# Sync queue: context loads, key transposes and QKV code loads issued from one unrolled loop in place of a hardware loop

A Trainium2 kernel in raw Bass, reviewed for correctness before it was run.

## The reference

~~~python
import numpy as np
import jax
import jax.numpy as jnp
def _softmax(x, axis=-1):
    return jax.nn.softmax(x, axis=axis)
def _gelu(x):
    return jax.nn.gelu(x, approximate=True)
def _silu(x):
    return jax.nn.silu(x)
def _sigmoid(x):
    return jax.nn.sigmoid(x)
def _layernorm(x, axis=-1, eps=1e-05):
    m = jnp.mean(x, axis=axis, keepdims=True)
    v = jnp.var(x, axis=axis, keepdims=True)
    return (x - m) / jnp.sqrt(v + eps)
def _scatter_add(tgt, idx, src, axis=0):
    return tgt.at[idx].add(src)
def _segment_sum(src, seg, n):
    return jax.ops.segment_sum(src, seg, n)
kernel_name = 'mk_perceiver_d1_seqx_r8_8704a6'
def setup_inputs(seed: int=0):
    np.random.seed(seed)
    _w = jnp.asarray
    def _rec_inputs():
        import jax
        import jax.numpy as jnp
        _rk = jax.random.key(seed)
        x = -0.0003929 + 0.9999 * jax.random.normal(jax.random.fold_in(_rk, 1), (1, 64, 256), jnp.float32)
        _lenS = 64 - jax.random.randint(jax.random.fold_in(_rk, 7), (1,), 0, max(1, 64 // 4) + 1, jnp.int32)
        _lenS2 = 6272 - jax.random.randint(jax.random.fold_in(_rk, 8), (1,), 0, max(1, 6272 // 4) + 1, jnp.int32)
        _ctx_2048P = jax.random.normal(jax.random.fold_in(_rk, 11), (1, 16, 256), jnp.float32)
        _ctx_2048c = jax.random.dirichlet(jax.random.fold_in(_rk, 511), 0.3 * jnp.ones((16,), jnp.float32), (1, 6272))
        _ctx_2048t = jnp.einsum('bsk,bkd->bsd', _ctx_2048c, _ctx_2048P)
        _ctx_2048t = _ctx_2048t * jax.lax.rsqrt(jnp.mean(jnp.square(_ctx_2048t)) + 1e-12) * 0.953939
        ctx_2048 = -0.000514642 + 1.00011 * (_ctx_2048t + 0.3 * jax.random.normal(jax.random.fold_in(_rk, 611), (1, 6272, 256), jnp.float32))
        return (x, ctx_2048)
    x, ctx_2048 = _rec_inputs()
    def _L0_xattn_setup():
        import jax, jax.numpy as jnp
        import numpy as np
        DIM = 256
        NHEADS = 32
        HEAD_DIM = DIM // NHEADS
        EPS = 1e-06
        def _rmsnorm(t):
            return t * jax.lax.rsqrt(jnp.mean(t * t, axis=-1, keepdims=True) + EPS)
        key = jax.random.key(seed)
        kx, kc, kq, kk, kv = jax.random.split(key, 5)
        x = jax.random.normal(kx, (2, 512, DIM), dtype=jnp.float32)
        context = jax.random.normal(kc, (2, 64, DIM), dtype=jnp.float32)
        std = 0.02
        Wq = jax.random.normal(kq, (DIM, DIM), dtype=jnp.float32) * std
        Wk = jax.random.normal(kk, (DIM, DIM), dtype=jnp.float32) * std
        Wv = jax.random.normal(kv, (DIM, DIM), dtype=jnp.float32) * std
        return {'x': x, 'context': context, 'Wq': Wq, 'Wk': Wk, 'Wv': Wv}
    _L0_xattn_all = _L0_xattn_setup()
    _L0_xattn_in = {k: v for k, v in _L0_xattn_all.items() if k in ('Wq', 'Wk', 'Wv')}
    del _L0_xattn_all
    def _L0_attn_setup():
        import jax, jax.numpy as jnp
        import numpy as np
        BLOCK = 32
        NUM_HEADS = 16
        HEAD_DIM = 128
        FP4_GRID = jnp.array([0.0, 0.5, 1.0, 1.5, 2.0, 3.0, 4.0, 6.0], dtype=jnp.float32)
        def quantize_to_mxfp4(w, block_size=BLOCK):
            D, F = w.shape
            blocks = w.reshape(D // block_size, block_size, F)
            amax = jnp.max(jnp.abs(blocks), axis=1)
            e = jnp.floor(jnp.log2(jnp.maximum(amax, 1e-12) / 6.0))
            scale = jnp.exp2(e)
            v = blocks / scale[:, None, :]
            idx = jnp.argmin(jnp.abs(jnp.abs(v)[..., None] - FP4_GRID), axis=-1)
            codes = jnp.sign(v) * FP4_GRID[idx]
            return (codes.reshape(D, F).astype(jnp.float32), scale.astype(jnp.float32))
        def _mxfp4_matmul(x, codes, scales, block_size=BLOCK):
            w = codes * jnp.repeat(scales, block_size, axis=0)
            return x @ w
        key = jax.random.key(seed)
        ks = jax.random.split(key, 9)
        B, S, D = (2, 256, 256)
        feat = NUM_HEADS * HEAD_DIM
        x = jax.random.normal(ks[0], (B, S, D), dtype=jnp.float32)
        def make_w(k, din, dout):
            w = jax.random.normal(k, (din, dout), dtype=jnp.float32) * (1.0 / np.sqrt(din))
            return quantize_to_mxfp4(w, BLOCK)
        wq_codes, wq_scales = make_w(ks[1], D, feat)
        wk_codes, wk_scales = make_w(ks[2], D, feat)
        wv_codes, wv_scales = make_w(ks[3], D, feat)
        wo_codes, wo_scales = make_w(ks[4], feat, D)
        bq = jnp.zeros((feat,), jnp.float32)
        bk = jnp.zeros((feat,), jnp.float32)
        bv = jnp.zeros((feat,), jnp.float32)
        bo = jnp.zeros((D,), jnp.float32)
        return {'x': x, 'wq_codes': wq_codes, 'wq_scales': wq_scales, 'bq': bq, 'wk_codes': wk_codes, 'wk_scales': wk_scales, 'bk': bk, 'wv_codes': wv_codes, 'wv_scales': wv_scales, 'bv': bv, 'wo_codes': wo_codes, 'wo_scales': wo_scales, 'bo': bo}
    _L0_attn_all = _L0_attn_setup()
    _L0_attn_in = {k: v for k, v in _L0_attn_all.items() if k in ('wq_codes', 'wq_scales', 'bq', 'wk_codes', 'wk_scales', 'bk', 'wv_codes', 'wv_scales', 'bv', 'wo_codes', 'wo_scales', 'bo')}
    del _L0_attn_all
    def _L0_ffn_setup():
        import jax, jax.numpy as jnp
        import numpy as np
        TOPK = 2
        N_EXPERTS = 8
        ROUTE_SCALE = 1.0
        key = jax.random.key(seed)
        ks = jax.random.split(key, 7)
        B, T, C = (4, 256, 256)
        H = 176
        HS = 352
        E = N_EXPERTS
        s = 0.02
        return {'x': jax.random.normal(ks[0], (B, T, C), jnp.float32), 'gate_w': jax.random.normal(ks[1], (E, C), jnp.float32) * s, 'gate_bias': jnp.zeros((E,), jnp.float32), 'shared_gw': jax.random.normal(ks[2], (2 * HS, C), jnp.float32) * s, 'shared_dw': jax.random.normal(ks[3], (C, HS), jnp.float32) * s, 'up_w': jax.random.normal(ks[4], (E, 2 * H, C), jnp.float32) * s, 'down_w': jax.random.normal(ks[5], (E, C, H), jnp.float32) * s}
    _L0_ffn_all = _L0_ffn_setup()
    _L0_ffn_in = {k: v for k, v in _L0_ffn_all.items() if k in ('gate_w', 'gate_bias', 'shared_gw', 'shared_dw', 'up_w', 'down_w')}
    del _L0_ffn_all
    return {'x': x, 'ctx_2048': ctx_2048, 'L0_xattn_Wq': _L0_xattn_in['Wq'], 'L0_xattn_Wk': _L0_xattn_in['Wk'], 'L0_xattn_Wv': _L0_xattn_in['Wv'], 'L0_attn_wq_codes': _L0_attn_in['wq_codes'], 'L0_attn_wq_scales': _L0_attn_in['wq_scales'], 'L0_attn_bq': _L0_attn_in['bq'], 'L0_attn_wk_codes': _L0_attn_in['wk_codes'], 'L0_attn_wk_scales': _L0_attn_in['wk_scales'], 'L0_attn_bk': _L0_attn_in['bk'], 'L0_attn_wv_codes': _L0_attn_in['wv_codes'], 'L0_attn_wv_scales': _L0_attn_in['wv_scales'], 'L0_attn_bv': _L0_attn_in['bv'], 'L0_attn_wo_codes': _L0_attn_in['wo_codes'], 'L0_attn_wo_scales': _L0_attn_in['wo_scales'], 'L0_attn_bo': _L0_attn_in['bo'], 'L0_ffn_gate_w': _L0_ffn_in['gate_w'], 'L0_ffn_gate_bias': _L0_ffn_in['gate_bias'], 'L0_ffn_shared_gw': _L0_ffn_in['shared_gw'], 'L0_ffn_shared_dw': _L0_ffn_in['shared_dw'], 'L0_ffn_up_w': _L0_ffn_in['up_w'], 'L0_ffn_down_w': _L0_ffn_in['down_w']}
def reference(x, ctx_2048, L0_xattn_Wq, L0_xattn_Wk, L0_xattn_Wv, L0_attn_wq_codes, L0_attn_wq_scales, L0_attn_bq, L0_attn_wk_codes, L0_attn_wk_scales, L0_attn_bk, L0_attn_wv_codes, L0_attn_wv_scales, L0_attn_bv, L0_attn_wo_codes, L0_attn_wo_scales, L0_attn_bo, L0_ffn_gate_w, L0_ffn_gate_bias, L0_ffn_shared_gw, L0_ffn_shared_dw, L0_ffn_up_w, L0_ffn_down_w):
    import jax
    import jax.numpy as jnp
    def _L0_xattn_ref(x, context, Wq, Wk, Wv):
        import jax, jax.numpy as jnp
        import numpy as np
        DIM = 256
        NHEADS = 32
        HEAD_DIM = DIM // NHEADS
        EPS = 1e-06
        def _rmsnorm(t):
            return t * jax.lax.rsqrt(jnp.mean(t * t, axis=-1, keepdims=True) + EPS)
        b, n, _ = x.shape
        m = context.shape[1]
        q = x @ Wq.T
        k_raw = context @ Wk.T
        v_raw = context @ Wv.T
        q = q.reshape(b, n, NHEADS, HEAD_DIM).transpose(0, 2, 1, 3)
        kv = jnp.concatenate([k_raw, v_raw], axis=-1)
        kv = kv.reshape(b, m, NHEADS, HEAD_DIM, 2)
        k = kv[..., 0].transpose(0, 2, 1, 3)
        v = kv[..., 1].transpose(0, 2, 1, 3)
        q = _rmsnorm(q)
        k = _rmsnorm(k)
        scale = HEAD_DIM ** (-0.5)
        scores = jnp.einsum('bhnd,bhmd->bhnm', q, k) * scale
        attn = jax.nn.softmax(scores, axis=-1)
        out = jnp.einsum('bhnm,bhmd->bhnd', attn, v)
        return out.transpose(0, 2, 1, 3).reshape(b, n, NHEADS * HEAD_DIM)
    def _L0_attn_ref(x, wq_codes, wq_scales, bq, wk_codes, wk_scales, bk, wv_codes, wv_scales, bv, wo_codes, wo_scales, bo):
        import jax, jax.numpy as jnp
        import numpy as np
        BLOCK = 32
        NUM_HEADS = 16
        HEAD_DIM = 128
        FP4_GRID = jnp.array([0.0, 0.5, 1.0, 1.5, 2.0, 3.0, 4.0, 6.0], dtype=jnp.float32)
        def quantize_to_mxfp4(w, block_size=BLOCK):
            D, F = w.shape
            blocks = w.reshape(D // block_size, block_size, F)
            amax = jnp.max(jnp.abs(blocks), axis=1)
            e = jnp.floor(jnp.log2(jnp.maximum(amax, 1e-12) / 6.0))
            scale = jnp.exp2(e)
            v = blocks / scale[:, None, :]
            idx = jnp.argmin(jnp.abs(jnp.abs(v)[..., None] - FP4_GRID), axis=-1)
            codes = jnp.sign(v) * FP4_GRID[idx]
            return (codes.reshape(D, F).astype(jnp.float32), scale.astype(jnp.float32))
        def _mxfp4_matmul(x, codes, scales, block_size=BLOCK):
            w = codes * jnp.repeat(scales, block_size, axis=0)
            return x @ w
        B, S, D = x.shape
        q = _mxfp4_matmul(x, wq_codes, wq_scales) + bq
        k = _mxfp4_matmul(x, wk_codes, wk_scales) + bk
        v = _mxfp4_matmul(x, wv_codes, wv_scales) + bv
        q = q.reshape(B, S, NUM_HEADS, HEAD_DIM)
        k = k.reshape(B, S, NUM_HEADS, HEAD_DIM)
        v = v.reshape(B, S, NUM_HEADS, HEAD_DIM)
        scores = jnp.einsum('bqhd,bkhd->bhqk', q, k) / jnp.sqrt(jnp.float32(HEAD_DIM))
        attn = jax.nn.softmax(scores, axis=-1)
        out = jnp.einsum('bhqk,bkhd->bqhd', attn, v).reshape(B, S, NUM_HEADS * HEAD_DIM)
        return _mxfp4_matmul(out, wo_codes, wo_scales) + bo
    def _L0_ffn_ref(x, gate_w, gate_bias, shared_gw, shared_dw, up_w, down_w):
        import jax, jax.numpy as jnp
        import numpy as np
        TOPK = 2
        N_EXPERTS = 8
        ROUTE_SCALE = 1.0
        B, T, C = x.shape
        xf = x.reshape(-1, C)
        yg = xf @ shared_gw.T
        y, g = jnp.split(yg, 2, axis=-1)
        shared = jax.nn.silu(g) * y @ shared_dw.T
        scores = jax.nn.sigmoid(xf @ gate_w.T)
        _, topk_idx = jax.lax.top_k(scores + gate_bias, TOPK)
        w = jnp.take_along_axis(scores, topk_idx, axis=-1)
        w = w / jnp.sum(w, axis=-1, keepdims=True) * ROUTE_SCALE
        out = jnp.zeros_like(xf)
        for e in range(N_EXPERTS):
            we = jnp.sum(jnp.where(topk_idx == e, w, 0.0), axis=-1)
            gu = xf @ up_w[e].T
            g_e, u_e = jnp.split(gu, 2, axis=-1)
            h = jax.nn.silu(g_e) * u_e
            out = out + h @ down_w[e].T * we[:, None]
        return (shared + out).reshape(B, T, C)
    x = x + _L0_xattn_ref(_layernorm(x, axis=-1), ctx_2048, L0_xattn_Wq, L0_xattn_Wk, L0_xattn_Wv)
    x = x + _L0_attn_ref(_layernorm(x, axis=-1), L0_attn_wq_codes, L0_attn_wq_scales, L0_attn_bq, L0_attn_wk_codes, L0_attn_wk_scales, L0_attn_bk, L0_attn_wv_codes, L0_attn_wv_scales, L0_attn_bv, L0_attn_wo_codes, L0_attn_wo_scales, L0_attn_bo)
    x = x + _L0_ffn_ref(_layernorm(x, axis=-1), L0_ffn_gate_w, L0_ffn_gate_bias, L0_ffn_shared_gw, L0_ffn_shared_dw, L0_ffn_up_w, L0_ffn_down_w)
    return x
_drawn_inputs = setup_inputs
def setup_inputs(seed=0):
    import zlib
    import numpy as np
    out = dict(_drawn_inputs(seed))
    spreads = {'L0_attn_bq': (0.0, 0.68),
     'L0_attn_bk': (0.0, 0.8),
     'L0_attn_bv': (0.0, 0.1),
     'L0_attn_bo': (0.0, 0.1),
     'L0_ffn_gate_bias': (0.0, 0.8)}
    factors = {'L0_ffn_gate_w': 8.0,
     'L0_ffn_shared_gw': 2.971,
     'L0_ffn_shared_dw': 3.065,
     'L0_ffn_up_w': 6.077,
     'L0_ffn_down_w': 6.018}
    for name, (base, spread) in spreads.items():
        noise = np.random.default_rng([zlib.crc32(name.encode()), seed]).standard_normal(out[name].shape)
        drawn = base * np.exp(spread * noise) if base else spread * noise
        out[name] = jnp.asarray(drawn.astype(out[name].dtype))
    for name, factor in factors.items():
        out[name] = (out[name] * factor).astype(out[name].dtype)
    return out
~~~

## The kernel before

This version passed the check below.

Parts that the change does not touch are left out, as marked.

~~~python
from contextlib import ExitStack
import concourse.bass as bass
from concourse import mybir
F32 = mybir.dt.float32
F32R = mybir.dt.float32r
F16 = mybir.dt.float16
U32 = mybir.dt.uint32
ACT = mybir.ActivationFunctionType
ALU = mybir.AluOpType
AX_X = mybir.AxisListType.X
P = 128
N = 64
D = 256
DC = D // P
M = 6272
T = M // P
XH, XD = 32, 8
PAIRS = XH // 2
TERMS = 3
ROWS = TERMS * XD
KC = XH * ROWS // P
HPC = 6
VW = 2 * XD + 1
CT = 32
CG = P // CT
HALF = N * XH // 2
SH, SD = 16, 128
GH = 4
G = SH // GH
FEAT = SH * SD
QB = 32
WS = 1024
SLOTS = 7
NSL = DC * FEAT // WS
NQKV = 3 * NSL
E, TOPK, H, HS = 8, 2, 176, 352
HC = H // 2
U = 4
PROJ, KV, TR, PV = 4, 3, 2, -1
FIRST, LAST = -(PROJ + 1), T - PV
LOOP0 = 1 - PV
ITERS = (T - PROJ - 1 - LOOP0) // U
LOOP1 = LOOP0 + ITERS * U
LAG = 5
LN_EPS, RMS_EPS = 1e-5, 1e-6
class Tile:
    def __init__(self, i, c):
        self.i, self.c = i, c
    def ahead(self, k):
        return Tile(self.i, self.c + k)
    def exists(self):
        return self.i is not None or 0 <= self.c < T
    def slot(self, n):
        return self.c % n
    def count(self, per=1, plus=0):
        at = per * self.c + plus
        if self.i is None:
            return at if at > 0 else None
        return self.i * (U * per) + at
    def landed(self):
        n = (self.c // 4 + 1) * 16
        return n if self.i is None else self.i * (16 * U // 4) + n
    def number(self):
        return self.c if self.i is None else self.i * U + self.c
def steps(engine, body, after):
    for c in range(FIRST, LOOP0):
        body(Tile(None, c))
        if c in after:
            after[c]()
    with engine.Fori(0, ITERS) as i:
        for j in range(U):
            body(Tile(i, LOOP0 + j))
    for c in range(LOOP1, LAST + 1):
        body(Tile(None, c))
def wait(engine, semaphore, count):
    if count is not None:
        engine.wait_ge(semaphore, count)
def perceiver(nc, x, ctx_t, xwq, xwkv, codes, scales, qkv_bias, bo, gate_w, gate_bias,
              shared_gw, shared_dw, up_w, down_w, eye, expert_ids, chunk_heads, out):
    with ExitStack() as stack:
        def sb(name, shape, dt=F32):
            return stack.enter_context(nc.sbuf_tensor(name, shape, dt))
        def sem(name):
            return stack.enter_context(nc.semaphore(name))
        once = {}
        def ready(name):
            if name not in once:
                once[name] = sem(name)
            return once[name]
        ident = sb("ident", [P, P])
        ident16 = sb("ident16", [P, P], F16)
        iota = sb("iota", [N, E])
        eps_ln = sb("eps_ln", [P, 1])
        eps_rms = sb("eps_rms", [P, 1])
        x_sb = sb("x_sb", [N, D])
        wq_sb = sb("wq_sb", [P, DC, D])
        wkv_f = sb("wkv_f", [P, DC, 2 * D])
        wkv_hi = sb("wkv_hi", [P, DC, 2 * D], F32R)
        wkv_lo = sb("wkv_lo", [P, DC, 2 * D], F32R)
        w_all = sb("w_all", [P, 4 * NSL, WS])
        s_ring = sb("s_ring", [P, 2, WS])
        bias_t = sb("bias_t", [SD, 3, SH])
        bo_sb = sb("bo_sb", [N, D])
        gate_sb = sb("gate_sb", [P, DC, E])
        gb_sb = sb("gb_sb", [N, E])
        sgw_sb = sb("sgw_sb", [P, DC, 2 * HS])
        sdw_sb = sb("sdw_sb", [P, 3, D])
        up_sb = sb("up_sb", [P, DC, E, 2 * H])
        dn_sb = sb("dn_sb", [HC, E, 2, D])
        ctx_f = sb("ctx_f", [P, 4, DC, P])
        ctx_hi = sb("ctx_hi", [P, 2, DC, P], F32R)
        ctx_lo = sb("ctx_lo", [P, 2, DC, P], F32R)
        kv_sb = sb("kv_sb", [P, 2, 2 * D])
        k_sq = sb("k_sq", [P, 2, D])
        k_ss = sb("k_ss", [P, 2, XH])
        k_ln = sb("k_ln", [P, 2, XH])
        k_r = sb("k_r", [P, 2, XH])
        k_n = sb("k_n", [P, 2, D])
        k12_room = sb("k12_room", [P, max(2 * WS, 2 * XH * ROWS)], F16)
        k12 = k12_room[:, 0:2 * XH * ROWS].rearrange("p (s h a d) -> p s h a d", s=2, h=XH, a=TERMS)
        v_flat = sb("v_flat", [P, 4 * PAIRS * VW])
        v_sb = v_flat[:].rearrange("p (s r v) -> p s r v", s=4, r=PAIRS)
        kT_room = sb("kT_room", [P, max(2 * WS, 4 * KC * P)], F16)
        kT = kT_room[:, 0:4 * KC * P].rearrange("p (s c m) -> p s c m", s=4, c=KC)
        q_blk = sb("q_blk", [P, KC, HPC, N], F16)
        blk_mask = sb("blk_mask", [P, KC, HPC])
        zeros = sb("zeros", [P, 512], F16)
        room = sb("room", [P, 6 * HALF])
        probs = room[:, 0:4 * HALF].rearrange("p (s h n) -> p s h n", s=2, h=2)
        tok_v = room[0:N, 0:FEAT]
        h_sb = sb("h_sb", [N, D])
        hT = sb("hT", [P, DC, N])
        bn = sb("bn", [N, 6])
        mv = sb("mv", [N, 2])
        rs = sb("rs", [N, 4])
        q_f = sb("q_f", [N, D])
        q_sq = sb("q_sq", [N, D])
        q_ss = sb("q_ss", [N, 3, XH])
        q_n = sb("q_n", [N, D])
        q_parts = sb("q_parts", [N, XH, TERMS, XD], F16)
        o_sb = sb("o_sb", [P, CG * P])
        o_den = sb("o_den", [N, 2, PAIRS])
        o_cat = sb("o_cat", [N, PAIRS, 2, XD])
        x1 = sb("x1", [N, D])
        x1b, x2 = q_f, q_sq
        qT = wkv_f[:].rearrange("p c (h n) -> p (c h) n", n=N)
        oT = wq_sb[:].rearrange("p c (h n) -> p (c h) n", n=N)
        s_slots = [s_ring[:, 0], s_ring[:, 1],
                   v_flat[:, 0:WS]]
        s_slots += [room[:, FEAT + k * WS:FEAT + (k + 1) * WS] for k in range(SLOTS - 3)]
        wo_s_slots = [k12_room[:, 0:2 * WS].bitcast(F32), kT_room[:, 0:2 * WS].bitcast(F32)]
        kTs = ctx_f[:].rearrange("p s c (h n) -> p (s c h) n", n=N)
        s_p = kv_sb[0:N].rearrange("p s (h n) -> p (s h) n", n=N)
        pT = q_blk[0:N].rearrange("p c h n -> p (c h n)").bitcast(F32).rearrange(
            "p (h n) -> p h n", n=N)[:, 0:SH]
        s_max = sb("s_max", [N, SH])
        s_sum = sb("s_sum", [N, SH])
        s_inv = sb("s_inv", [N, SH])
        g_sc = sb("g_sc", [N, E])
        g_sel = sb("g_sel", [N, E])
        g_top = sb("g_top", [N, E])
        g_idx = sb("g_idx", [N, E], U32)
        g_idf = sb("g_idf", [N, E])
        g_m1 = sb("g_m1", [N, E])
        g_m = sb("g_m", [N, E])
        g_w = sb("g_w", [N, E])
        g_sum = sb("g_sum", [N, 2])
        g_we = sb("g_we", [N, E])
        cuts = [0]
        for size in (2 * HS, 2 * HS, HS, E * H, 2 * E * N, 3 * N):
            cuts.append(cuts[-1] + size)
        sig, act_g, h_sh, h_ex, heT, hsT = (room[:, a:b] for a, b in zip(cuts, cuts[1:]))
        sig = sig[0:N].rearrange("p (s n) -> p s n", s=2)
        act_g = act_g[0:N].rearrange("p (s n) -> p s n", s=2)
        h_sh = h_sh[0:N]
        h_ex = h_ex[0:N].rearrange("p (e n) -> p e n", e=E)
        heT = heT[0:HC].rearrange("p (k n) -> p k n", n=N)
        hsT = hsT.rearrange("p (c n) -> p c n", n=N)
        ps = stack.enter_context(nc.psum_tensor("ps", [P, 8, 512], F32))
        ps_scores = [ps[:, 0:2, :], ps[:, 2:4, :]]
        ps_kv = ps[:, 4, :]
        ps_o = ps[:, 6, :]
        ps_oT = ps[0:N, 0:2, :].rearrange("p s (r v) -> p s r v", v=CT)
        ctx_in = [sem(f"ctx_in{k}") for k in range(4)]
        ctx_hi_done, ctx_lo_done = sem("ctx_hi_done"), sem("ctx_lo_done")
        kv_mm, kv_copied, sq_done, ss_done = sem("kv_mm"), sem("kv_copied"), sem("sq_done"), sem("ss_done")
        ln_done, r_done, kn_done = sem("ln_done"), sem("r_done"), sem("kn_done")
        k1_done, k2_done, v_done = sem("k1_done"), sem("k2_done"), sem("v_done")
        keys_in = [sem(f"keys_in{k}") for k in range(4)]
        scores_mm, exp_done, pv_done = sem("scores_mm"), sem("exp_done"), sem("pv_done")
        scales_in = [sem(f"scales_in{k}") for k in range(SLOTS)]
        wo_scales_in = [sem(f"wo_scales_in{k}") for k in range(2)]
        deq_done, wo_deq_done = sem("deq_done"), sem("wo_deq_done")
        qk_mm, v_mm, v_out = sem("qk_mm"), sem("v_mm"), sem("v_out")
        biased, att_mm, att_max, att_shifted = (
            sem("biased"), sem("att_mm"), sem("att_max"), sem("att_shifted"))
        att_exp, att_sum, att_inv, att_p, pT_mm, pT_out = (
            sem("att_exp"), sem("att_sum"), sem("att_inv"), sem("att_p"), sem("pT_mm"), sem("pT_out"))
        oT_mm, oT_out = sem("oT_mm"), sem("oT_out")
        up_mm, sig_done, gs_done, hid_done, hT_mm = (
            sem("up_mm"), sem("sig_done"), sem("gs_done"), sem("hid_done"), sem("hT_mm"))
        block = stack.enter_context(nc.Block())
        @block.sync
        def _(sp):
            sp.dma_start(x_sb[:], x).then_inc(ready("x_in"), 16)
            sp.dma_start(wkv_f[:], xwkv).then_inc(ready("wkv_in"), 16)
            def load(tile):
                wait(sp, ctx_hi_done, tile.count(plus=-3))
                wait(sp, ctx_lo_done, tile.count(plus=-3))
                sp.dma_start(ctx_f[:, tile.slot(4)], ctx_t[bass.ds(tile.number(), 1)].rearrange(
                    "t p c m -> p (t c) m")).then_inc(ctx_in[tile.slot(4)], 16)
            def load_codes(k, landed):
                sp.dma_start(w_all[:, bass.ds(k, 1)], codes[:, bass.ds(k, 1)]).then_inc(landed, 16)
            def load_scales(k, slot, landed):
                sp.dma_start(slot, scales[k].unsqueeze(1).to_broadcast([P // QB, QB, WS])).then_inc(landed, 16)
            def turn(tile):
                wait(sp, k2_done, tile.count(plus=1))
                wait(sp, scores_mm, tile.count(2, -6))
                rows = k12[:, tile.slot(2)].rearrange("p h a d -> p (h a d)")
                sp.dma_start_transpose(kT[:, tile.slot(4)], rows).then_inc(keys_in[tile.slot(4)], 16)
            ahead = 2 * U + LOOP0
            for t in range(2):
                load(Tile(None, t))
            sp.dma_start(wq_sb[:], xwq).then_inc(ready("wq_in"), 16)
            for t in range(2, ahead):
                load(Tile(None, t))
                if t >= LAG:
                    turn(Tile(None, t - LAG))
            turns = ITERS - 2
            assert turns <= NQKV
            with sp.Fori(0, turns) as i:
                for j in range(U):
                    load(Tile(i, ahead + j))
                    turn(Tile(i, ahead + j - LAG))
                load_codes(i, ready("codes_in"))
            for t in range(ahead + turns * U, T + LAG):
                if t < T:
                    load(Tile(None, t))
                turn(Tile(None, t - LAG))
            for k in range(turns, NQKV):
                load_codes(k, ready("codes_in"))
            for n in range(2):
                load_scales(n, s_slots[n], scales_in[n])
            for k in range(NQKV, 4 * NSL):
                load_codes(k, ready("wo_codes_in"))
            for dst, src in ((bias_t[:], qkv_bias), (bo_sb[:], bo.to_broadcast([N, D])), (gate_sb[:], gate_w),
                             (gb_sb[:], gate_bias.to_broadcast([N, E])), (sgw_sb[:], shared_gw),
                             (sdw_sb[:, 0:2], shared_dw[0:2 * P].rearrange("(c p) n -> p c n", p=P)),
                             (sdw_sb[0:HS - 2 * P, 2], shared_dw[2 * P:HS]),
                             (up_sb[:], up_w), (dn_sb[:], down_w)):
                sp.dma_start(dst, src).then_inc(ready("tail_in"), 16)
            sp.wait_ge(pv_done, 2 * T)
            for n in range(2, NQKV):
                if n >= SLOTS:
                    sp.wait_ge(deq_done, n - SLOTS + 1)
                load_scales(n, s_slots[n % SLOTS], scales_in[n % SLOTS])
                if n % 3 == 2:
                    m = n // 3
                    if m >= 2:
                        sp.wait_ge(wo_deq_done, m - 1)
                    load_scales(NQKV + m, wo_s_slots[m % 2], wo_scales_in[m % 2])
            sp.wait_ge(ready("y"), 1)
            sp.dma_start(out, x1[:]).then_inc(ready("out_written"), 16)
            sp.wait_ge(ready("out_written"), 16)
        @block.gpsimd
        def _(pool):
            pool.memset(zeros[:], 0.0).then_inc(ready("zeros"), 1)
            pool.memset(v_sb[:, :, :, VW - 1], 1.0).then_inc(ready("v_ones"), 1)
            def step(t):
                split, keys, sq = t.ahead(PROJ + 1), t.ahead(TR), t.ahead(KV)
                if sq.exists():
                    wait(pool, kv_copied, sq.count(plus=1))
                    wait(pool, ss_done, sq.count(plus=-1))
                    nc.gpsimd.tensor_tensor(k_sq[:, sq.slot(2)], kv_sb[:, sq.slot(2), 0:D],
                                            kv_sb[:, sq.slot(2), 0:D], ALU.mult).then_inc(sq_done, 1)
                if keys.exists():
                    wait(pool, k1_done, keys.count(plus=1))
                    nc.gpsimd.tensor_tensor(
                        k12[:, keys.slot(2), :, 2, :],
                        k_n[:, keys.slot(2)].rearrange("p (h d) -> p h d", d=XD),
                        k12[:, keys.slot(2), :, 0, :], ALU.subtract).then_inc(k2_done, 1)
                if split.exists():
                    wait(pool, ctx_hi_done, split.count(plus=1))
                    nc.gpsimd.tensor_tensor(ctx_lo[:, split.slot(2)], ctx_f[:, split.slot(4)],
                                            ctx_hi[:, split.slot(2)].bitcast(F32),
                                            ALU.subtract).then_inc(ctx_lo_done, 1)
            steps(pool, step, {})
            pool.wait_ge(ready("wo_codes_in"), NSL * 16)
            for m in range(NSL):
                pool.wait_ge(wo_scales_in[m % 2], (m // 2 + 1) * 16)
                w = w_all[:, NQKV + m]
                nc.gpsimd.tensor_tensor(w, w, wo_s_slots[m % 2], ALU.mult).then_inc(wo_deq_done, 1)
        def layernorm_act(act, name):
            act.wait_ge(ready(name + "_stats"), 2)
            nc.scalar.activation(rs[:, 0:1], mv[:, 1:2], ACT.Ln, bias=eps_ln[0:N]).then_inc(ready(name + "_ln"), 1)
            act.wait_ge(ready(name + "_ln"), 1)
            nc.scalar.activation(rs[:, 1:2], rs[:, 0:1], ACT.Exp, scale=-0.5).then_inc(ready(name + "_r"), 1)
        @block.scalar
        def _(act):
            nc.scalar.preload_act_table_set("natural_log_exp_and_others")
            act.dma_start(ident[:], eye).then_inc(ready("eye_in"), 16)
            act.dma_start(iota[:], expert_ids).then_inc(ready("ids_in"), 16)
            act.dma_start(blk_mask[:], chunk_heads).then_inc(ready("mask_in"), 16)
            act.wait_ge(ready("eps_set"), 2)
            layernorm_act(act, "ln1")
            def queries_copied():
                act.wait_ge(ready("q_mm"), 1)
                nc.scalar.activation(q_f[:], ps[0:N, 0, 0:D], ACT.Copy).then_inc(ready("q_copied"), 1)
            def queries_rms():
                act.wait_ge(ready("q_ss"), 1)
                nc.scalar.activation(q_ss[:, 1], q_ss[:, 0], ACT.Ln, bias=eps_rms[0:N],
                                     scale=1.0 / XD).then_inc(ready("q_ln"), 1)
                act.wait_ge(ready("q_ln"), 1)
                nc.scalar.activation(q_ss[:, 2], q_ss[:, 1], ACT.Exp, scale=-0.5).then_inc(ready("q_r"), 1)
            def exps(t, half):
                wait(act, scores_mm, t.count(2, half + 1))
                wait(act, pv_done, t.count(2, half - 3))
                nc.scalar.activation(probs[:, t.slot(2), half], ps_scores[half].rearrange("p b n -> p (b n)"),
                                     ACT.Exp).then_inc(exp_done, 1)
            def step(t):
                if t.exists():
                    exps(t, 0)
                if t.exists():
                    exps(t, 1)
                r = t.ahead(KV)
                if r.exists():
                    a = r.slot(2)
                    wait(act, ss_done, r.count(plus=1))
                    nc.scalar.activation(k_ln[:, a], k_ss[:, a], ACT.Ln, bias=eps_rms[:],
                                         scale=1.0 / XD).then_inc(ln_done, 1)
                    wait(act, ln_done, r.count(plus=1))
                    wait(act, kn_done, r.count(plus=-1))
                    nc.scalar.activation(k_r[:, a], k_ln[:, a], ACT.Exp, scale=-0.5).then_inc(r_done, 1)
                kv = t.ahead(PROJ)
                if kv.exists():
                    wait(act, kv_mm, kv.count(plus=1))
                    wait(act, sq_done, kv.count(plus=-1))
                    wait(act, v_done, kv.count(plus=-1))
                    wait(act, kn_done, kv.count(plus=-1))
                    nc.scalar.activation(kv_sb[:, kv.slot(2)], ps_kv, ACT.Copy).then_inc(kv_copied, 1)
            steps(act, step, {-4: queries_copied, -3: queries_rms})
            layernorm_act(act, "ln2")
            for g in range(G + 1):
                if g >= 1:
                    act.wait_ge(pT_mm, g)
                    nc.scalar.activation(pT[:, (g - 1) * GH:g * GH], ps[0:N, 5, 0:GH * N].rearrange(
                        "p (h n) -> p h n", n=N), ACT.Copy).then_inc(pT_out, 1)
                if g < G:
                    act.wait_ge(v_mm, g + 1)
                    nc.scalar.activation(tok_v[:, g * 512:(g + 1) * 512], ps[0:N, 2], ACT.Copy).then_inc(v_out, 1)
                    heads = slice(g * GH, (g + 1) * GH)
                    act.wait_ge(att_shifted, g + 1)
                    nc.scalar.activation(s_p[:, heads], s_p[:, heads], ACT.Exp,
                                         scale=float(SD) ** -0.5).then_inc(att_exp, 1)
            layernorm_act(act, "ln3")
            act.wait_ge(ready("gate_mm"), 1)
            nc.scalar.activation(g_sc[:], ps[0:N, 6, 0:E], ACT.Sigmoid).then_inc(ready("gate_scores"), 1)
            for g in range(E + 1):
                act.wait_ge(up_mm, g + 1)
                if g >= 2:
                    act.wait_ge(gs_done, g - 1)
                w = HS if g == 0 else H
                nc.scalar.activation(sig[:, g % 2, 0:w], ps[0:N, 1 if g == 0 else 2 + (g - 1) % 4, 0:w],
                                     ACT.Sigmoid).then_inc(sig_done, 1)
        def layernorm_dve(dve, name, src):
            st = ready(name + "_stats")
            nc.vector.bn_stats(bn[:], src).then_inc(st, 1)
            dve.wait_ge(st, 1)
            nc.vector.bn_aggr(mv[:], bn[:]).then_inc(st, 1)
            dve.wait_ge(st, 2)
            newton = ready(name + "_newton")
            nc.vector.tensor_scalar(rs[:, 2:3], mv[:, 1:2], LN_EPS, None, ALU.add).then_inc(newton, 1)
            dve.wait_ge(newton, 1)
            dve.wait_ge(ready(name + "_r"), 1)
            nc.vector.tensor_scalar(rs[:, 3:4], rs[:, 2:3], rs[:, 1:2], rs[:, 1:2], ALU.mult,
                                    ALU.mult).then_inc(newton, 1)
            dve.wait_ge(newton, 2)
            nc.vector.tensor_scalar(rs[:, 2:3], rs[:, 3:4], -0.5, 1.5, ALU.mult, ALU.add).then_inc(newton, 1)
            dve.wait_ge(newton, 3)
            nc.vector.tensor_scalar(rs[:, 3:4], rs[:, 2:3], rs[:, 1:2], None, ALU.mult).then_inc(newton, 1)
            dve.wait_ge(newton, 4)
            nc.vector.tensor_scalar(h_sb[:], src, mv[:, 0:1], rs[:, 3:4], ALU.subtract,
                                    ALU.mult).then_inc(ready(name + "_h"), 1)
        @block.vector
        def _(dve):
            nc.vector.memset(eps_ln[:], LN_EPS).then_inc(ready("eps_set"), 1)
            nc.vector.memset(eps_rms[:], RMS_EPS).then_inc(ready("eps_set"), 1)
            dve.wait_ge(ready("x_in"), 16)
            layernorm_dve(dve, "ln1", x_sb[:])
            dve.wait_ge(ready("eye_in"), 16)
            nc.vector.tensor_copy(ident16[:], ident[:]).then_inc(ready("ident16"), 1)
            dve.wait_ge(ready("wkv_in"), 16)
            nc.vector.tensor_copy(wkv_hi[:], wkv_f[:]).then_inc(ready("wkv_hi"), 1)
            dve.wait_ge(ready("wkv_hi"), 1)
            nc.vector.tensor_tensor(wkv_lo[:], wkv_f[:], wkv_hi[:].bitcast(F32), ALU.subtract).then_inc(
                ready("wkv_lo"), 1)
            dve.wait_ge(ready("ln1_hT_mm"), 1)
            nc.vector.tensor_copy(hT[:], ps[:, 5, 0:DC * N].rearrange("p (c n) -> p c n", c=DC)).then_inc(
                ready("ln1_hT"), 1)
            qn = q_n[:].rearrange("p (h d) -> p h d", d=XD)
            def queries_squared():
                dve.wait_ge(ready("q_copied"), 1)
                nc.vector.tensor_tensor(q_sq[:], q_f[:], q_f[:], ALU.mult).then_inc(ready("q_sq"), 1)
                dve.wait_ge(ready("q_sq"), 1)
                nc.vector.tensor_reduce(q_ss[:, 0], q_sq[:].rearrange("p (h d) -> p h d", d=XD), AX_X,
                                        ALU.add).then_inc(ready("q_ss"), 1)
            def queries_split():
                dve.wait_ge(ready("q_r"), 1)
                nc.vector.scalar_tensor_tensor(
                    qn, q_f[:].rearrange("p (h d) -> p h d", d=XD), float(XD) ** -0.5,
                    q_ss[:, 2].unsqueeze(2).to_broadcast([N, XH, XD]), ALU.mult, ALU.mult).then_inc(
                    ready("q_n"), 1)
                dve.wait_ge(ready("q_n"), 1)
                for a in (0, 2):
                    nc.vector.tensor_copy(q_parts[:, :, a, :], qn).then_inc(ready("q_parts"), 1)
                dve.wait_ge(ready("q_parts"), 2)
                nc.vector.tensor_tensor(q_parts[:, :, 1, :], qn, q_parts[:, :, 0, :],
                                        ALU.subtract).then_inc(ready("q_parts"), 1)
            def queries_placed():
                dve.wait_ge(ready("qT_mm"), 1)
                dve.wait_ge(ready("mask_in"), 16)
                q_t = ps[:, 1, :].bitcast(F16)[:, 0:KC * N].rearrange("p (c n) -> p c n", c=KC)
                nc.vector.tensor_tensor(q_blk[:], q_t.unsqueeze(2).to_broadcast([P, KC, HPC, N]),
                                        blk_mask[:].unsqueeze(3).to_broadcast([P, KC, HPC, N]),
                                        ALU.mult).then_inc(ready("q_blk"), 1)
            def step(t):
                split = t.ahead(PROJ + 1)
                if split.exists():
                    a = split.slot(4)
                    n = (split.c // 4 + 1) * 16
                    dve.wait_ge(ctx_in[a], n if split.i is None else split.i * (16 * U // 4) + n)
                    wait(dve, kv_mm, split.count(plus=-1))
                    nc.vector.tensor_copy(ctx_hi[:, split.slot(2)], ctx_f[:, a]).then_inc(ctx_hi_done, 1)
                r = t.ahead(KV)
                if r.exists():
                    wait(dve, sq_done, r.count(plus=1))
                    wait(dve, ln_done, r.count(plus=-1))
                    nc.vector.tensor_reduce(k_ss[:, r.slot(2)], k_sq[:, r.slot(2)].rearrange(
                        "p (h d) -> p h d", d=XD), AX_X, ALU.add).then_inc(ss_done, 1)
                if r.exists():
# ... lines 441 to 445 left out
                if r.exists():
# ... lines 447 to 452 left out
                    wait(dve, kn_done, r.count(plus=1))
                    back = r.ahead(-2)
                    if back.exists():
                        dve.wait_ge(keys_in[back.slot(4)], back.landed())
# ... lines 457 to 476 left out
            nc.vector.tensor_copy(hT[:], ps[:, 5, 0:DC * N].rearrange("p (c n) -> p c n", c=DC)).then_inc(
                ready("ln2_hT"), 1)
            dve.wait_ge(ready("codes_in"), NQKV * 16)
            def dequantise(g, w):
                n = 3 * g + w
# ... lines 482 to 572 left out
        def _(pe):
# ... lines 574 to 629 left out
            def step(t):
                pv, kv = t.ahead(PV), t.ahead(PROJ)
                for half in range(2):
                    if t.exists():
# ... lines 634 to 652 left out
            transpose_h("ln2")
            wo = w_all[:, NQKV:].rearrange("p s (h n) -> p (s h) n", n=D)
            for g in range(G + 1):
                if g < G:
# ... lines 657 to 741 left out
def kernel(x, ctx_2048, L0_xattn_Wq, L0_xattn_Wk, L0_xattn_Wv, L0_attn_wq_codes, L0_attn_wq_scales,
# ... lines 743 to 745 left out
           L0_ffn_down_w):
    import numpy as np
    import concourse.bacc as bacc
    from concourse.bass_utils import run_bass_kernel_spmd
    def rows(w):
# ... lines 751 to 754 left out
    codes = [rows(c).reshape(P, DC, NSL, 512).transpose(0, 2, 1, 3).reshape(P, NSL, WS) for c in (L0_attn_wq_codes, L0_attn_wk_codes, L0_attn_wv_codes)]
    codes = [np.stack(codes, axis=2).reshape(P, NQKV, WS)]
    codes.append(np.asarray(L0_attn_wo_codes).reshape(SH, SD, D).transpose(1, 0, 2).reshape(P, NSL, WS))
    nb = P // QB
    scales = [np.asarray(c).reshape(DC, nb, NSL, 512).transpose(2, 1, 0, 3).reshape(NSL, nb, WS)
              for c in (L0_attn_wq_scales, L0_attn_wk_scales, L0_attn_wv_scales)]
    scales = [np.stack(scales, axis=1).reshape(NQKV, nb, WS)]
    scales.append(np.asarray(L0_attn_wo_scales).reshape(NSL, WS // D, nb, D).transpose(0, 2, 1, 3)
                  .reshape(NSL, nb, WS))
# ... lines 764 to 766 left out
    arrays = {
# ... lines 768 to 783 left out
        "expert_ids": np.tile(np.arange(E, dtype=np.float32), (N, 1)),
# ... lines 785 to 788 left out
    args = [nc.dram_tensor(n, a.shape, mybir.dt.from_np(a.dtype), kind="ExternalInput").ap()
            for n, a in arrays.items()]
    out = nc.dram_tensor("out", (N, D), F32, kind="ExternalOutput").ap()
# ... lines 792 to 795 left out
~~~

## The change

The sync engine streams context tiles in, issues the key transposes five tiles behind, and spreads the loads of the QKV weight codes between them. This version drops the `Fori` loop with its register-held counts and unrolls the whole steady part in Python, so every wait count and address is an immediate. One code slab is issued after every fourth context tile. The slabs left over follow the loop, before the scales and the output-projection codes.

~~~diff
--- before.py
+++ after.py
@@ -225,20 +225,15 @@
             for t in range(2, ahead):
                 load(Tile(None, t))
                 if t >= LAG:
                     turn(Tile(None, t - LAG))
-            turns = ITERS - 2
-            assert turns <= NQKV
-            with sp.Fori(0, turns) as i:
-                for j in range(U):
-                    load(Tile(i, ahead + j))
-                    turn(Tile(i, ahead + j - LAG))
-                load_codes(i, ready("codes_in"))
-            for t in range(ahead + turns * U, T + LAG):
+            for t in range(ahead, T + LAG):
                 if t < T:
                     load(Tile(None, t))
+                    if t % U == 3:
+                        load_codes(t // U - 1, ready("codes_in"))
                 turn(Tile(None, t - LAG))
-            for k in range(turns, NQKV):
+            for k in range(T // U - 1, NQKV):
                 load_codes(k, ready("codes_in"))
             for n in range(2):
                 load_scales(n, s_slots[n], scales_in[n])
             for k in range(NQKV, 4 * NSL):
~~~

## The check

The check is the build for the chip, then a run in the instruction-level simulator with its race detector on. The run must end, and the outputs must be finite and agree with the reference within bounds. The ways it can end:

A. it passes
B. a data race: two accesses to the same memory (SBUF, PSUM or DRAM) that nothing orders, a PSUM bank conflict among them
C. a semaphore race: a wait that different increments can meet, or an increment or clear that is not ordered with a wait and can change what the wait sees
D. deadlock or hang: instructions wait on each other for ever, whether the build finds the cycle, the simulator stops, or the run times out
E. NaN or inf turns up in an output or on the way
F. wrong values: finite, but they differ from the reference by more than the check allows
G. a read of memory that was never written or still holds another tile's data, or an access out of bounds
H. the build refuses the kernel: no space, an operand or instruction that the hardware rules do not allow, or a check of the builder such as low-precision accumulation
I. the chip stops the program with an error

## The review, before the run

Constants first. T = 6272/128 = 49, U = 4, LOOP0 = 1 - PV = 2, so `ahead = 2 * U + LOOP0` = 10. NSL = 2·2048/1024 = 4 and NQKV = 12. ITERS = 42//4 = 10, so the old `turns` was 8.

**Context loads.** Tiles 0–1 and 2–9 are loaded as before, and the new loop loads t = 10..48. That makes 49 loads, each once. `load` still waits for `ctx_hi_done` and `ctx_lo_done` at t-3, so tile t-4 has been read out of its `ctx_f` slot before it is overwritten. The vector engine's wait count, `(split.c // 4 + 1) * 16`, still matches one increment of 16 per four tiles on each `ctx_in[k]`. Safe.

**Key transposes.** The prologue issues tiles 0–4 and the new loop (t up to 53) issues 5–48, so there are 49 in all. Their waits on `k2_done` and `scores_mm` have the same values as before, now as immediates. The order of load(t) before turn(t-5) is unchanged, so no new cycle arises between them. All transposes stay on the SP queue. Safe.

**Forms.** `Tile(None, t)` and `load_codes` with a Python integer were already used in the prologue and the tail. No new operand form reaches the builder.

**Code slabs.** This is the place that deserves the least trust. The old code issued `load_codes(i)` for i = 0..7 and then k = 8..11, which is 12 slabs. The new condition is `if t % U == 3:` with index `t // U - 1`, over t = 10..48:

- t = 11 gives 11//4 - 1 = 1.
- t = 15 gives 2, and t = 19 gives 3.
- This continues to t = 43, which gives 9, and t = 47, which gives 10.

These are ten loads, k = 1..10. The remainder `range(T // U - 1, NQKV)` is range(11, 12), which is only k = 11. Index 0 would need t = 7. That tile belongs to the earlier loop `for t in range(2, ahead)`, which issues no codes. The later `range(NQKV, 4 * NSL)` covers only the wo slabs and increments another semaphore. Slab 0 is therefore never loaded.

**Count against wait.** `codes_in` receives 11 × 16 = 176. The vector engine executes `dve.wait_ge(ready("codes_in"), NQKV * 16)`, which asks for 192. Nothing else shown increments `codes_in`, so the wait can never be met.

**Does something else fail earlier?** The wait stands in front of `dequantise`, so the unwritten `w_all[:, 0]` is not read first. The cross-attention phase does not use the codes and should run to its end.

After that the other queues stall too:

- SP passes `pv_done`, issues scales 2–6, and stops at n = 7 on `deq_done` >= 1.
- Pool multiplies wo slabs 0 and 1, whose scales go out at n = 2 and n = 5. It then waits for slab 2's scales, which SP would issue at n = 8.
- PE's QKV products need dequantised weights, and ACT waits for `v_mm`.

No engine can make progress, and the run never ends.

**Races.** The slabs go to disjoint parts of `w_all`, and their semaphore is waited on only for the full total. Per-slot semaphores for `ctx_in` and `keys_in` are unchanged. Issuing codes two tiles earlier in the stream changes timing only.

**Numerics, PSUM, shapes.** Untouched by the change.

Chances: A 2%, B 1%, C 1%, D 93%, E 0.5%, F 0.5%, G 1.5%, H 0.5%, I 0%.

Forecast: D.

## The result

The version deadlocked.

~~~text
DeadlockException: Deadlock detected!
simulate(): machine quiescent with 54 timeline(s) still parked — deadlock:
  core 0 I-1128: parked on SemWait { wait: SyncWait { sync_type: semaphore, id: 157, ant_name: Some("codes_in"), wait_mode: sem_ge_imm, wait_value: Some(192), wait_reg: None }, receive_overhead_ns: 11 }
  core 0 I-1878: parked on DeviceAcquire { device: Engine { engine: PE, component: WAIT_STAGE }, role: OTHER, parts: DeviceParts { mask: 65535, mode: 0 } }
  core 0 I-1878: parked on SemWait { wait: SyncWait { sync_type: semaphore, id: 132, ant_name: Some("deq_done"), wait_mode: sem_ge_imm, wait_value: Some(1), wait_reg: None }, receive_overhead_ns: 29 }
  core 0 I-1879: parked on DeviceAcquire { device: Engine { engine: PE, component: WAIT_STAGE }, role: OTHER, parts: DeviceParts { mask: 65535, mode: 0 } }
  core 0 I-1880: parked on DeviceAcquire { device: Engine { engine: PE, component: WAIT_STAGE }, role: OTHER, parts: DeviceParts { mask: 65535, mode: 0 } }
  core 0 I-1881: parked on DeviceAcquire { device: Engine { engine: PE, component: WAIT_STAGE }, role: OTHER, parts: DeviceParts { mask: 65535, mode: 0 } }
  core 0 I-1882: parked on DeviceAcquire { device: Engine { engine: PE, component: WAIT_STAGE }, role: OTHER, parts: DeviceParts { mask: 65535, mode: 0 } }
  core 0 I-1883: parked on DeviceAcquire { device: Engine { engine: PE, component: WAIT_STAGE }, role: OTHER, parts: DeviceParts { mask: 65535, mode: 0 } }
  core 0 I-1884: parked on DeviceAcquire { device: Engine { engine: PE, component: WAIT_STAGE }, role: OTHER, parts: DeviceParts { mask: 65535, mode: 0 } }
  core 0 I-1885: parked on DeviceAcquire { device: Engine { engine: PE, component: WAIT_STAGE }, role: OTHER, parts: DeviceParts { mask: 65535, mode: 0 } }
  core 0 I-1887: parked on DeviceAcquire { device: Engine { engine: PE, component: ISSUE_QUEUE }, role: OTHER, parts: DeviceParts { mask: 65535, mode: 0 } }
  core 0 I-2146: parked on DeviceAcquire { device: Engine { engine: Pool, component: WAIT_STAGE }, role: OTHER, parts: DeviceParts { mask: 65535, mode: 0 } }
  core 0 I-372: parked on SemWait { wait: SyncWait { sync_type: semaphore, id: 132, ant_name: Some("deq_done"), wait_mode: sem_ge_imm, wait_value: Some(1), wait_reg: None }, receive_overhead_ns: 0 }
  core 0 I-512: parked on SemWait { wait: SyncWait { sync_type: semaphore, id: 130, ant_name: Some("wo_scales_in0"), wait_mode: sem_ge_imm, wait_value: Some(32), wait_reg: None }, receive_overhead_ns: 35 }
[cut]
~~~

## The repair

A later version passed the same check. Against the failing version:

~~~diff
--- before.py
+++ after.py
@@ -223,22 +223,22 @@
                 load(Tile(None, t))
             sp.dma_start(wq_sb[:], xwq).then_inc(ready("wq_in"), 16)
             for t in range(2, ahead):
                 load(Tile(None, t))
                 if t >= LAG:
                     turn(Tile(None, t - LAG))
             for t in range(ahead, T + LAG):
                 if t < T:
                     load(Tile(None, t))
-                    if t % U == 3:
-                        load_codes(t // U - 1, ready("codes_in"))
+                    if (t - ahead) % U == U - 1:
+                        load_codes((t - ahead) // U, ready("codes_in"))
                 turn(Tile(None, t - LAG))
-            for k in range(T // U - 1, NQKV):
+            for k in range((T - ahead) // U, NQKV):
                 load_codes(k, ready("codes_in"))
             for n in range(2):
                 load_scales(n, s_slots[n], scales_in[n])
             for k in range(NQKV, 4 * NSL):
                 load_codes(k, ready("wo_codes_in"))
             for dst, src in ((bias_t[:], qkv_bias), (bo_sb[:], bo.to_broadcast([N, D])), (gate_sb[:], gate_w),
                              (gb_sb[:], gate_bias.to_broadcast([N, E])), (sgw_sb[:], shared_gw),
                              (sdw_sb[:, 0:2], shared_dw[0:2 * P].rearrange("(c p) n -> p c n", p=P)),
                              (sdw_sb[0:HS - 2 * P, 2], shared_dw[2 * P:HS]),
~~~

## Why

**The fault.** The unrolled loop starts at `ahead` = 10 but numbers the code slabs from tile 0:

`if t % U == 3:` / `load_codes(t // U - 1, ready("codes_in"))`

With U = 4 and T = 49, the condition holds at t = 11, 15, …, 47. The indices `t // U - 1` are then 1, 2, …, 10. Slab 0 would need t = 7, and that tile is loaded by the earlier `for t in range(2, ahead)`, which issues no codes. The remainder `range(T // U - 1, NQKV)` is range(11, 12), so it adds only slab 11.

Eleven of the twelve QKV slabs are issued. `codes_in` can reach 11 × 16 = 176 and no further.

**How the message comes about.** In code order, the increments come first. SP issues slabs 1 to 10 inside the loop and slab 11 right after it. The wo slabs that follow increment `wo_codes_in`, not `codes_in`.

The waiter is the vector engine, after the cross-attention steps: `dve.wait_ge(ready("codes_in"), NQKV * 16)`. It asks for 192, and the tool shows exactly that: `codes_in`, `wait_value: Some(192)`. No SP instruction shown after slab 11 raises `codes_in`, so this is a missing increment at the root. It is not a pair of engines that merely got out of step.

The other parked waits follow from it:

- SP passes `sp.wait_ge(pv_done, 2 * T)`, issues scales 2 to 6, and at n = 7 waits for `deq_done` ≥ 7 − 7 + 1 = 1. Of the two waits for `deq_done` 1 in the message, I-372 fits this one.
- I-1878, on PE, waits for the same value.
- `wo_scales_in0` ≥ 32 is Pool's wait at m = 2, `(m // 2 + 1) * 16`. SP would issue those scales at n = 8, behind its own stopped wait.
- `deq_done` is, by its name and its waits, raised by the dequantisation, which comes after the vector engine's wait for 192.

**The repair.** Two changes act together. The loop now uses `(t - ahead) % U == U - 1` with index `(t - ahead) // U`. It fires at t = 13, 17, …, 45 and gives indices 0 to 8, which is nine slabs. The remainder `range((T - ahead) // U, NQKV)` is range(39 // 4, 12) and gives slabs 9, 10 and 11. Every index from 0 to 11 is issued once, and `codes_in` reaches 192.

This is a cure, since slab 0 is now loaded. Lowering the vector engine's wait to 176 would only have removed the hang: `w_all[:, 0]` would then be dequantised without ever having been written (not run).

The changed remainder line is needed as well. With the new indices and the old `range(11, 12)`, slabs 9 and 10 would be missing (not run).

The unrolling, the `if t < T:` guard and the `turn` calls are the same in the failing and the passing version and have no part in the fault.

**What stays open.** Most of `dequantise` and of the PE code is left out, so where `deq_done` is incremented is inferred from the waits. The message is cut after 14 lines of its 54 parked timelines.

## On a chip

Yes, the kernel would hang on a chip, since the vector engine waits for 192 on a semaphore that only ever receives 176. This rests on the count in the code; the Trainium skill's "Debugging Trainium Hangs" lists unsatisfiable semaphore waits among the causes of a hang. No run on a chip is shown.

## The review in hindsight

The review was right in both letter and cause. The step that decided it was listing the indices that the new condition produces (1 to 10, then 11) instead of accepting `t // U - 1` and `T // U - 1` because they agree with each other. It then set 11 × 16 = 176 against the wait for 192.

Its secondary waits for SP, Pool and PE also fit the tool's lines: SP stopped at n = 7 on `deq_done` ≥ 1, Pool stopped on the scales of wo slab 2, and PE stopped for want of dequantised weights. ACT's wait for `v_mm` is not among the lines printed before the cut.

One remark is loose: "Issuing codes two tiles earlier in the stream changes timing only." Two tiles is the shift of the first issue, from after tile 13 to after tile 11. For slabs 1 to 7 the shift is six tiles: slab 1 moved from after tile 17 to after tile 11. Slabs 8 to 10 moved from behind the context stream to after tiles 39, 43 and 47. The forecast does not depend on it.

## What to carry to other kernels

When a counted hardware loop is unrolled into a loop over another variable, list the indices that the new expression produces, from the first trip on, and check that loop and remainder together cover the whole range once. A loop that starts at an offset needs that offset accounted for, so that the index is 0 at the first trip the condition picks and the remainder starts right after the last index the loop produced. Then multiply the number of issues by the increment and compare it with the wait: eleven loads of 16 cannot meet a wait for twelve.
